# A change to a kernel

A Trainium2 kernel in raw Bass. Each change is traced through the code before it is run; then its result is given, and at the end why.

## The inputs

From the reference program:

~~~python
kernel_name = 'mk_seq_preln_d1_jaxref_r4_95ad8f'
~~~

The reference program's inputs, by name, type and shape:

~~~text
L0_attn_hidden_states: float32 [1, 2048, 512]
L0_attn_Wq: float32 [512, 512]
L0_attn_Wk: float32 [512, 512]
L0_attn_Wv: float32 [512, 512]
L0_attn_Wb: float32 [512, 8]
L0_attn_conv_q: float32 [512, 4]
L0_attn_conv_k: float32 [512, 4]
L0_attn_conv_v: float32 [512, 4]
L0_attn_norm_w: float32 [64]
L0_attn_Wo: float32 [512, 512]
L0_ffn_gate_w: float32 [16, 512]
L0_ffn_expert_up_w: float32 [16, 704, 512]
L0_ffn_expert_down_w: float32 [16, 512, 352]
L0_ffn_shared_up_w: float32 [1408, 512]
L0_ffn_shared_down_w: float32 [512, 704]
~~~

## The kernel

This version passes the check below. Parts that the changes do not touch are left out, as marked.

~~~python
from contextlib import ExitStack
import concourse.bass as bass
from concourse import mybir
F32 = mybir.dt.float32
I32 = mybir.dt.int32
ALU = mybir.AluOpType
ACT = mybir.ActivationFunctionType
AX = mybir.AxisListType
P = 128
T, D = 2048, 512
H, DH = 8, 64
NT = T // P
DC = D // P
HH = H // 2
TAPS = 4
HALO = TAPS - 1
E = 16
# ... lines 18 to 31 left out
HB = C // 2
# ... lines 33 to 43 left out
TPG = GN // P
# ... lines 45 to 77 left out
def local_routing(dve, link, linked, lg, z, sc, rank, sel, mx, sm, gs, grank, gsel, tri, pa, pb, s_z, s_e, s_sel, lo, n, part):
# ... lines 79 to 88 left out
    def ties_of_earlier(m, k):
        b = pb[:, 0:m * k * k].rearrange("p (t e j) -> p t e j", e=k, j=k)
        link(dve.tensor_tensor(b, b, tri[:, 0:k, 0:k].unsqueeze(1).to_broadcast([P, m, k, k]), ALU.mult))
    def count(out, m, k):
        link(dve.tensor_tensor(pa[:, 0:m * k * k], pa[:, 0:m * k * k], pb[:, 0:m * k * k], ALU.add))
# ... lines 94 to 109 left out
    if part == 2:
        linked()
        beats(gs[:, at, :], pa, G, ALU.is_gt)
        beats(gs[:, at, :], pb, G, ALU.is_equal)
# ... lines 114 to 124 left out
    if 4 <= part < 4 + ranks:
        four = slice(lo + TPG * ((part - 4) // 2), lo + TPG * ((part - 4) // 2) + TPG)
        linked()
        if part % 2 == 0:
            beats(sc[:, four, :], pa, E, ALU.is_gt)
            beats(sc[:, four, :], pb, E, ALU.is_equal)
# ... lines 131 to 147 left out
def least(eng, sem, n):
    if n > 0:
        eng.wait_ge(sem, n)
def attention(nc, es, x_d, wq_d, wk_d, wv_d, wb_d, cq_d, ck_d, cv_d, nw_d, wo_d, gw_d, shu_d, shd_d, region, wsh,
# ... lines 152 to 154 left out
    def sem(name):
        return es.enter_context(nc.semaphore(name))
# ... lines 157 to 181 left out
    wb, cw, nw = sb("wb", [P, DC, H]), sb("cw", [P, 3 * DC, TAPS]), sb("nw", [P, 1])
# ... lines 183 to 188 left out
    th, sk, ske, rk, rs, hb, ssq = (sb(n, [P, 2 * H]) for n in ("th", "sk", "ske", "rk", "rs", "hb", "ssq"))
    sqk = [sb(f"sqk{i}", [P, 2 * H]) for i in range(2)]
    ng = [sb(f"ng{i}", [P, 2 * H]) for i in range(4)]
    qe = [sb(f"qe{i}", [P, 2 * H]) for i in range(4)]
    vh = [sb(f"vh{i}", [P, D]) for i in range(VH_RING)]
    NP = [sb(f"NP{i}", [P, H * C]) for i in range(NP_RING)]
    TT = [sb(f"TT{i}", [P, H * C]) for i in range(TT_RING)]
    PT = [sb(f"PT{i}", [P, H * C]) for i in range(2)]
    LX, LT = route["keep"][:, 0:HB * HB], route["keep"][:, HB * HB:2 * HB * HB]
    xg, sa, ssg = sh["xg"], sh["sa"], sh["ssg"]
    s_wup, s_wdn, s_xgl, s_sgp, s_sup, s_ssg, s_sa, s_sdn, s_sacc = (sh[n] for n in (
        "w_up", "w_down", "xg_loaded", "gate_psum", "up_psum", "silu", "gated", "down_psum", "added"))
    pa, pb, zc = sb("prod_a", [P, 1024]), sb("prod_b", [P, 1024]), sb("zc", [P, 256])
    Wt = sb("Wt", [P, H * HB])
    Rs, Us, S = sb("Rs", [P, D]), sb("Us", [P, D]), sb("S", [P, HH * DH])
    osb, osq = [sb(f"osb{i}", [P, D]) for i in range(2)], sb("osq", [P, D])
    so, ro = sb("so", [P, H]), sb("ro", [P, H])
    oT = sb("oT", [P, DC, P])
    x2r, x2n = [sb(f"x2r{i}", [P, D]) for i in range(2)], [sb(f"x2n{i}", [P, D]) for i in range(2)]
    st2, mv2, r2, nm2 = sb("st2", [P, 6]), sb("mv2", [P, 2]), sb("r2", [P, 1]), sb("nm2", [P, 1])
    x2g = sb("x2g", [P, DC, P])
    nd_d = dram("gram_blocks", (NT, 4 * H, HB * HB))
    vd_d, td_d = dram("inverse_turned", (DC, P, HB * HB)), dram("inverse_rows", (DC, P, HB * HB))
    def bank(name, n=1):
        return es.enter_context(nc.psum_tensor(name, [P, n, D], F32))
    pProj, pS, pT0, pT1, pG, pC = bank("pProj"), bank("pS"), bank("pT0"), bank("pT1"), bank("pG", 2), bank("pC", 2)
    s_xl, s_no, s_la, s_x2l, s_x2s, s_xns, s_shl, s_shs = ([sem(f"{n}{i}") for i in range(2)] for n in (
# ... lines 216 to 224 stand in the diff
     s_x2Tp, s_x2g, s_lgp, s_lg, s_QS, s_hb, s_ske, s_ng, c_dve, c_pool, c_conv) = (sem(n) for n in (
         "ln1_stats", "ln1_rstd", "xn_ready", "xnT_psum", "xnT_ready", "beta_psum", "tanh_done", "proj_psum", "raw_ready",
         "halo_ready", "conv_done", "silu_done", "k_tok_psum", "k_tok_ready", "k_squared", "k_sums",
         "q_tok_psum", "q_squared", "q_sums", "v_tok_psum", "v_ready", "coefs", "q_coefs", "gram_psum", "gram_scaled",
         "P_psum", "P_ready", "inverse_done", "W_psum", "W_ready", "X_psum", "X_ready", "TT_scaled",
         "R_psum", "R_ready", "U_psum", "U_ready", "O_psum", "O_ready", "S_psum", "S_ready", "o_squared", "o_sums",
         "on_ready", "oT_psum", "oT_ready", "y_psum", "x2_ready", "ln2_stats", "ln2_rstd", "x2n_ready",
         "x2nT_psum", "x2nT_ready", "logit_psum", "logits_ready", "QS_psum", "beta_halves", "k_sums_eps", "ng_ready", "dve_chain", "pool_chain", "conv_chain"))
    def pair_ok(p):
        return 0 <= p < PAIRS
    def opening(u, s):
        return SLOTS * (u + 6) + s
    def place(p, i):
        if p >= 2:
            return 3 * DC * p + i
        return DC * p + i if i < DC else 2 * DC * (p + 1) + i - DC
    def chunk(n):
        if n >= 6 * DC:
            return divmod(n, 3 * DC)
        if n < 2 * DC:
            return divmod(n, DC)
        p, i = divmod(n - 2 * DC, 2 * DC)
        return p, i + DC
    EARLY = 9 * DC
    INVERT = 21
    ROUTE_AT, ROUTE_PARTS = (NT - TPG + 2, 2), 5 + 2 * (NG - 1)
    def tile_ok(t):
        return 0 <= t < NT
# ... lines 253 to 271 left out
    def heads_of(ap, t, w=DH):
        one = ap[:, H * (t % 2):H * (t % 2) + H]
# ... lines 274 to 279 left out
        whole = buf[:, :] if len(buf.shape) == 2 else buf
        return bass.AP(whole.tensor, whole.offset + off, [list(whole.ap[0])] + [list(d) for d in dims])
    with nc.Block() as block:
        @block.sync
        def _(sp):
            xv = x_d.rearrange("b (t p) d -> (b t) p d", p=P)
            av, nv = acc_d.rearrange("(t p) d -> t p d", p=P), x2n_d.rearrange("(t p) d -> t p d", p=P)
            ov = out.rearrange("b (t p) d -> (b t) p d", p=P)
            rows = xs_d.rearrange("(q p) (c n) -> q p c n", p=P, c=DC)
            zeroed = [0]
            def load_x(t):
                least(sp, s_xTp, t - 1)
                sp.dma_start(xin[t % 2][:, :], xv[t]).then_inc(s_xl[t % 2], 16)
            def store_gram(t):
                sp.wait_ge(s_N, t + 1)
                for b in range(4):
                    lane = nd_d[t][H * b:H * b + H, :].rearrange("g (i k) -> i g k", k=HB)
                    sp.dma_start(lane, block_rows(NP[t % NP_RING], b)[:, :, HB * (b % 2):HB * (b % 2) + HB])\
                        .then_inc(s_no[t % 2], 16)
            def load_lanes(t):
                b = t // 4
                sp.wait_ge(s_no[t % 2], 64 * (t // 2 + 1))
                least(sp, s_I, b - 1)
# ... lines 303 to 310 stand in the diff
                    lanes = slice(4 * H * (t % 4) + H * b, 4 * H * (t % 4) + H * b + H)
                    at = slice(HB * (b % 2), HB * (b % 2) + HB)
                    sp.dma_start(block_rows(TT[t % TT_RING], b)[:, :, at],
                                 vd_d[t // 4][lanes, :].rearrange("g (j i) -> j g i", i=HB)).then_inc(s_tt[t % TT_RING], 16)
                    if b % 2 == 0:
                        sp.dma_start(block_rows(NP[t % NP_RING], b)[:, :, 0:HB],
                                     td_d[t // 4][lanes, :].rearrange("g (i k) -> i g k", k=HB))\
                            .then_inc(s_tt[t % TT_RING], 16)
            def load_shared_up(i):
                cols_ = slice(0, 5 * P) if i == 0 else slice(5 * P, UPCOLS)
                sp.dma_start(wsh["up"][:, :, cols_], shu_d.rearrange("(c p) n -> p c n", p=P)[:, :, cols_]).then_inc(s_wup[i], 16)
            def load_shared_down():
                for i in range(2):
                    sp.dma_start(wsh["down"][EDGE * i:EDGE * i + EDGE, 0, :], shd_d[0:EDGE, :]).then_inc(s_wdn, 16)
                sp.dma_start(wsh["down"][:, 1:UNITS, :], shd_d[EDGE:SI, :].rearrange("(c p) n -> p c n", p=P)).then_inc(s_wdn, 16)
            def load_group(gr):
                sp.wait_ge(s_xts, 16 * TPG * (gr + 1))
                for i in range(TPG):
                    sp.dma_start(xg[gr % 2][:, :, P * i:P * i + P],
                                 xT_d[TPG * gr + i].rearrange("p (c n) -> p c n", c=DC)).then_inc(s_xgl[gr % 2], 16)
            def load_sums(j):
                sp.wait_ge(s_x2s[j % 2], 16 * (j // 2 + 1))
                sp.dma_start(sq[j % 2][:, :], av[j]).then_inc(s_shl[j % 2], 16)
            def zero_rows():
                if zeroed[0] < NQ:
                    sp.dma_start(rows[zeroed[0]], zeros[:, :].unsqueeze(1).to_broadcast([P, DC, RW // DC])).then_inc(s_zeroed, 16)
# ... lines 337 to 339 left out
            order = ((1, wk_d), (2, wv_d), (0, wq_d))
            sp.dma_start(w3[:, 1], wk_d.rearrange("(c p) n -> p c n", p=P)).then_inc(s_w3[1], 16)
            sp.dma_start(wb[:, :, :], wb_d.rearrange("(c p) n -> p c n", p=P)).then_inc(s_wload, 16)
            for i, w in enumerate((cq_d, ck_d, cv_d)):
                sp.dma_start(cw[:, DC * i:DC * i + DC, :], w.rearrange("(c p) n -> p c n", p=P)).then_inc(s_wload, 16)
            for i, w in order[1:]:
                sp.dma_start(w3[:, i], w.rearrange("(c p) n -> p c n", p=P)).then_inc(s_w3[i], 16)
            for i in range(2):
                sp.dma_start(nw[DH * i:DH * i + DH, :], nw_d.rearrange("(p o) -> p o", o=1)).then_inc(s_wo, 16)
            sp.dma_start(wo[:, :, :], wo_d.rearrange("(c p) n -> p c n", p=P)).then_inc(s_wo, 16)
            sp.dma_start(gw[:, :, :], gw_d.rearrange("(c p) n -> p c n", p=P)).then_inc(s_wo, 16)
            sp.wait_ge(s_const, 5)
            sp.wait_ge(s_init, TT_RING)
            for u in range(FIRST, LAST):
                even = u % 2 == 0
                for s in range(SLOTS):
                    if s == 0:
                        p = (u + 8) // 2
                        if even and pair_ok(p) and p > 0:
                            load_x(2 * p)
                            load_x(2 * p + 1)
                        if tile_ok(u - 2):
# ... lines 362 to 384 stand in the diff
                        v = u - 2
                        sp.wait_ge(s_x2n, v + 1)
                        sp.dma_start(nv[v], x2n[v % 2][:, :]).then_inc(s_xns[v % 2], 16)
                        sp.wait_ge(s_x2g, v + 1)
                        sp.dma_start(xT_d[v], x2g[:, :, :]).then_inc(s_xts, 16)
                    if s == 3 and tile_ok(u):
                        least(sp, s_x2n, u - 1)
                        least(sp, s_x2s[u % 2], 16 * (u // 2))
                        sp.dma_start(x2r[u % 2][:, :], xv[u]).then_inc(s_x2l[u % 2], 16)
# ... lines 394 to 405 stand in the diff
                        load_shared_up(0)
                    if u == 11 and s == 0:
                        sp.wait_ge(s_silu, 3 * DC * PAIRS)
                        load_group(0)
                    if u == 12 and s == 0:
                        load_shared_up(1)
                    if u == 13 and s == 0:
                        load_shared_down()
                        load_group(1)
                    if u == 12 and s == 0:
                        sp.wait_ge(s_kss, NT)
                        sp.wait_ge(s_qss, NT)
                        for j in range(2):
                            load_sums(j)
                    for j in range(EARLY_TILES):
                        if fill_slot(u, s) == event_slot(down_end(j)) + 1:
                            sp.wait_ge(s_sacc, j + 1)
                            sp.dma_start(ov[j], sq[j % 2][:, :]).then_inc(s_shs[j % 2], 16)
# ... lines 424 to 430 stand in the diff
                sp.wait_ge(s_x2s[par], 16 * NT // 2)
                sp.wait_ge(s_xns[par], 16 * NT // 2)
                sp.wait_ge(s_shs[par], 16 * EARLY_TILES // 2)
                sp.wait_ge(s_xgl[par], 16 * TPG)
            sp.wait_ge(s_xts, 16 * NT)
            sp.wait_ge(s_zeroed, 16 * NQ)
        @block.gpsimd
        def _(pool):
            links = [0]
            def link(ins):
                ins.then_inc(c_pool, 1)
                links[0] += 1
                pool.wait_ge(c_pool, links[0])
            pool.memset(ident[:, :], 0.0).then_inc(s_const, 1)
            pool.memset(causal[:, :], 1.0).then_inc(s_const, 1)
            pool.memset(zeros[:, :], 0.0).then_inc(s_const, 1)
            pool.memset(nhalf[:, :], -0.5).then_inc(s_zero, 1)
            pool.memset(raw[:, :, 0:HALO], 0.0).then_inc(s_halo, 3)
            pool.wait_ge(s_const, 3)
            pool.affine_select(out=ident[:, :], in_=ident[:, :], compare_op=ALU.not_equal, fill=1.0,
                               base=0, pattern=[[-1, P]], channel_multiplier=1).then_inc(s_const, 1)
            for c in range(2):
                link(pool.affine_select(out=causal[cols(c, C), :], in_=causal[cols(c, C), :], compare_op=ALU.is_ge, fill=0.0,
                                        base=0, pattern=[[1, C]], channel_multiplier=-1))
            pool.memset(nhalf[:, :], -0.5).then_inc(s_const, 1)
            pool.memset(route["tri"][:, :, :], 1.0).then_inc(s_zero, 1)
            pool.wait_ge(s_zero, 2)
            pool.affine_select(out=route["tri"][:, :, :], in_=route["tri"][:, :, :], compare_op=ALU.is_gt, fill=0.0,
                               base=0, pattern=[[1, E], [-1, E]], channel_multiplier=0).then_inc(s_zero, 1)
            pool.wait_ge(s_const, 5)
# ... lines 461 to 490 left out
            def o_norm(t):
# ... lines 492 to 495 left out
                link(pool.tensor_tensor(ro[:, :], ro[:, :], qe[t // 2 % 4][:, H * (t % 2):H * (t % 2) + H], ALU.add))
                link(pool.tensor_tensor(ro[:, :], ro[:, :], nhalf[:, 0:H], ALU.pow))
                o = by_head(osb[t % 2][:, :])
                pool.tensor_tensor(o, o, ro[:, :].unsqueeze(2).to_broadcast([P, H, DH]), ALU.mult).then_inc(s_on, 1)
# ... lines 500 to 506 left out
            for u in range(FIRST, LAST):
                even = u % 2 == 0
                for s in range(SLOTS):
                    if s == 0:
                        if tile_ok(u):
                            scale_inverse(u)
                        if tile_ok(u - 2):
                            rstd2(u - 2)
                        if not even and pair_ok((u + 7) // 2) and u != -5:
                            rstd1((u + 7) // 2)
                    if s == 1 and tile_ok(u - 1):
# ... lines 518 to 528 left out
                    if s == 0 and not even and pair_ok((u + 5) // 2) and u != -3:
                        beta_halves((u + 5) // 2)
                    if s == 2 and not even and pair_ok((u + 5) // 2) and u != -3:
                        k_lengths((u + 5) // 2)
                    if s == 2 and even and pair_ok((u + 6) // 2) and u + 6 > 2:
                        halo((u + 6) // 2, 2)
                    if s == 4 and even and pair_ok((u + 4) // 2) and u != -4:
                        q_coefs((u + 4) // 2)
                    if s == 5 and not even and pair_ok((u + 7) // 2) and u + 7 > 2:
# ... lines 538 to 540 left out
        def _(act):
# ... lines 542 to 552 left out
            def tanh(p):
                act.wait_ge(s_bp, p + 1)
                least(act, s_hb, p)
                act.activation(th[:, :], pT0[:, 0, 0:2 * H], ACT.Tanh, scale=0.5).then_inc(s_th, 1)
# ... lines 557 to 590 left out
            def w_copy(t):
                act.wait_ge(s_Wp, t + 1)
                least(act, s_Xp, t)
                for c in range(2):
                    r = slice(C * c, C * c + HB)
                    act.activation(Wt[r, :], pT1[r, 0, 0:H * HB], ACT.Copy).then_inc(s_W, 1)
            def x_copy(t):
                act.wait_ge(s_Xp, t + 1)
                for c in range(2):
                    r = slice(C * c, C * c + HB)
                    act.activation(TT[t % TT_RING][r, :].rearrange("p (g n) -> p g n", n=C)[:, :, HB:C],
                                   pT1[r, 0, 0:H * HB].rearrange("p (g n) -> p g n", n=HB), ACT.Copy).then_inc(s_X, 1)
# ... lines 603 to 629 left out
            def x2T_copy(t):
                act.wait_ge(s_x2Tp, t + 1)
                least(act, s_lgp, t)
                least(act, s_xts, 16 * t)
# ... lines 634 to 645 left out
            act.wait_ge(s_wload, 4 * 16)
            act.wait_ge(s_S0, 1)
            for u in range(FIRST, LAST):
                even = u % 2 == 0
                pk = (u + 6) // 2
                old = (u + 4) // 2
                new = (u + 7) // 2
                for s in range(SLOTS):
                    if tile_ok(u) and s in (2, 5):
                        s_copy(u, s // 3)
                        o_copy(u, s // 3)
                    if even and pair_ok(pk):
                        raw_copy(3 * DC * pk + s)
                    if not even and pair_ok((u + 5) // 2):
                        raw_copy(3 * DC * ((u + 5) // 2) + SLOTS + s)
                    if tile_ok(u) and s in (1, 4):
                        u_copy(u, s // 3)
                    if tile_ok(u) and s == 0:
                        x_copy(u)
                    if even and s == 0 and pair_ok(pk) and pk != 1:
# ... lines 666 to 676 left out
                    if even and s == 1 and pair_ok(old):
                        silu(3 * DC * old + 10)
                        silu(3 * DC * old + 11)
                    if even and s in (3, 5) and pair_ok(pk):
                        for g in range(2):
                            silu(3 * DC * pk + s - 3 + g)
                    if not even and s in (1, 3, 5) and pair_ok((u + 5) // 2):
                        for g in range(2):
                            silu(3 * DC * ((u + 5) // 2) + 3 + s + g)
                    if even and s in (2, 3) and pair_ok(old) and old > 0:
                        q_squares(2 * old + s - 2)
                    if not even and pair_ok((u + 5) // 2) and s in (0, 1) and u != -3:
                        k_rows(u + 5 + s)
                    if not even and pair_ok(new) and new != 1:
# ... lines 691 to 694 left out
                    if s == 0 and tile_ok(u - 1):
                        o_square(u - 1)
                    if s == 1 and tile_ok(u - 2):
                        make_x2n(u - 2)
                    if s == 2 and tile_ok(u - 2):
                        x2T_copy(u - 2)
                    if s == 3 and tile_ok(u - 1):
                        oT_copy(u - 1)
                    if s == 5 and tile_ok(u + 1):
# ... lines 704 to 710 left out
        def _(pe):
# ... lines 712 to 727 left out
            def betas(p):
                pe.wait_ge(s_xnT, 2 * p + 2)
                if p == 0:
                    pe.wait_ge(s_wload, 4 * 16)
                if p == 1:
                    pe.wait_ge(s_ksq, 2)
                for h in range(2):
                    for k in range(DC):
                        mm = pe.matmul(pT0[:, 0, H * h:H * h + H], xnT[p % 2][:, k, cols(h, P)], wb[:, k, :],
# ... lines 737 to 782 left out
            def gram(t, u):
                p = t // 2
                least(pe, s_N, t)
                if t % 2 == 0:
                    least(pe, s_PT, capped(u + 2))
                for n in range(HH):
                    for c in range(2):
                        for f in range(2):
                            kk = kq[p % KQ_RING][half(f), n, tok(t, c)]
                            mm = pe.matmul(pG[cols(c, C), f, cols(n)], kk, kk, start=True, stop=True)
                mm.then_inc(s_G, 1)
# ... lines 794 to 802 left out
            def merge_w(t):
                pe.wait_ge(s_tt[t % TT_RING], 96 * (t // TT_RING + 1))
                least(pe, s_x2, t - 1)
                for g in range(H):
# ... lines 807 to 811 left out
            def merge_x(t):
                pe.wait_ge(s_W, 2 * t + 2)
                for g in range(H):
# ... lines 815 to 865 left out
            def out_proj(t):
                pe.wait_ge(s_oT, t + 1)
                if t == 0:
                    pe.wait_ge(s_wos, DC)
# ... lines 870 to 922 left out
            def shared_down_edge(j):
                gr, i = divmod(j, TPG)
                rows = slice(EDGE * (j % 2), EDGE * (j % 2) + EDGE)
                if i == 0:
                    pe.wait_ge(s_edge, gr + 1)
# ... lines 928 to 952 left out
            pe.wait_ge(s_const, 5)
            pe.wait_ge(s_S0, 1)
# ... lines 955 to 957 left out
            mm.then_inc(s_zS, 1)
            for u in range(FIRST, LAST):
                even = u % 2 == 0
                pk = (u + 6) // 2
                pq = (u + 5) // 2
                old = (u + 4) // 2
                new = (u + 7) // 2
                for s in range(SLOTS):
                    if tile_ok(u) and s in (0, 3):
                        hop_r(u, s // 3)
                    if tile_ok(u) and s in (2, 5):
                        hop_o(u, s // 3)
                    if s == 1 and tile_ok(u + 1):
                        scores(u + 1)
                    if even and pair_ok(pk):
                        project(3 * DC * pk + s)
                    if not even and pair_ok(pq):
                        project(3 * DC * pq + SLOTS + s)
                    if tile_ok(u) and s in (1, 4):
# ... lines 977 to 981 left out
                    if opening(u, s) in (10, 11):
                        kT(opening(u, s) - 8)
                    if opening(u, s) in (9, 11, 13, 15):
                        gram((opening(u, s) - 9) // 2, u)
                    if opening(u, s) in (14, 15):
                        vT_turn(opening(u, s) - 14)
                    if opening(u, s) in (18, 19):
                        qT(opening(u, s) - 18)
                    if s == 0:
                        if tile_ok(u):
                            merge_x(u)
                        if even and pair_ok(pk) and pk != 1:
                            betas(pk)
                        if not even and pair_ok(pq) and pq != 1:
                            kT(2 * pq)
                    if s == 1:
                        if not even and pair_ok(pq) and pq != 1:
                            kT(2 * pq + 1)
                        if tile_ok(u - 3):
                            gate(u - 3)
                    if s == 2:
                        if tile_ok(u - 2):
# ... lines 1004 to 1016 stand in the diff
                        if tile_ok(u - 1):
                            out_proj(u - 1)
                        if even and pair_ok(old) and old > 0:
# ... lines 1020 to 1032 stand in the diff
        @block.vector
        def _(dve):
            links, convs = [0], [0]
            def link(ins):
                ins.then_inc(c_dve, 1)
                links[0] += 1
            def linked():
                dve.wait_ge(c_dve, links[0])
            def ln1_stats(p):
                least(dve, s_r1, p)
                for i in range(2):
                    dve.wait_ge(s_xl[i], 16 * (p + 1))
                    link(dve.bn_stats(st1[:, i, :], xin[i][:, :]))
                linked()
                for i in range(2):
                    dve.bn_aggr(mv1[:, i, :], st1[:, i, :]).then_inc(s_st1, 1)
            def conv(g):
                dve.wait_ge(s_raw, 2 * (g + 2))
                for j in range(TAPS - 1):
                    if j:
                        dve.wait_ge(c_conv, convs[0])
                    for h in range(2):
                        i = chunk(g + h)[1]
# ... lines 1056 to 1064 left out
            def k_sums(t):
                dve.wait_ge(s_ksq, t + 1)
                least(dve, s_ske, t // 2)
                dve.tensor_reduce(sk[:, cols(t % 2, H)], by_head(sq[t % 2][:, :]), AX.X, ALU.add).then_inc(s_kss, 1)
# ... lines 1069 to 1079 left out
            def q_sums(t):
                dve.wait_ge(s_qsq, t + 1)
                least(dve, s_qe, t // 2)
                dve.tensor_reduce(ssq[:, cols(t % 2, H)], by_head(sq[t % 2][:, :]), AX.X, ALU.add).then_inc(s_qss, 1)
            def make_v(t):
# ... lines 1085 to 1087 left out
                dve.tensor_tensor(by_head(vh[t % VH_RING][:, :]), by_head(pT0[:, 0, :]),
                                  sqk[t // 2 % 2][:, cols(t % 2, H)].unsqueeze(2).to_broadcast([P, H, DH]), ALU.mult)\
                   .then_inc(s_vh, 1)
            def scale_gram(t):
                dve.wait_ge(s_G, t + 1)
                dve.wait_ge(s_ng, t // 2 + 1)
                least(dve, s_Xp, t - NP_RING + 1)
                dve.tensor_tensor(half_major(NP[t % NP_RING][:, :]), two_banks(pG), heads_of(ng[t // 2 % 4], t), ALU.mult)\
                   .then_inc(s_N, 1)
# ... lines 1097 to 1125 left out
            def seed(b, i):
                M = LA[b % 2]
                if i == 1:
                    link(dve.tensor_copy(grid(LX, 1, (264, 4)), grid(M, 32, (264, 4))))
# ... lines 1130 to 1132 left out
                link(dve.tensor_tensor(prod, grid(M, 32 * i, (264, 4), (0, i), (1, i)),
                                       grid(LX, 0, (264, 4), (32, i), (1, i)), ALU.mult))
                linked()
                link(dve.tensor_reduce(grid(LX, i, (264, 4), (32, i)), prod, AX.X, ALU.add))
            def turn_blocks():
                linked()
                link(dve.tensor_copy(grid(LT, 0, (264, 4), (32, 8), (1, 8)), grid(LX, 0, (264, 4), (1, 8), (32, 8))))
            def eight_z(b, m):
                M, r = LA[b % 2], 16 * m * 33
                link(dve.tensor_tensor(grid(pa, 512 * m, (64, 8), (8, 8), (1, 8)), grid(M, r + 8 * 32, (0, 8), (32, 8), (1, 8)),
                                       grid(LX, r, (32, 8), (0, 8), (1, 8)), ALU.mult))
            def eight_t(m):
                r = 16 * m * 33 + 8 * 33
                link(dve.tensor_tensor(grid(pa, 512 * m, (64, 8), (8, 8), (1, 8)), grid(LT, r, (32, 8), (0, 8), (1, 8)),
# ... lines 1147 to 1150 left out
            def eight_rows(m):
                r = 16 * m * 33 + 8 * 32
                link(dve.tensor_reduce(grid(LT, r, (32, 8), (1, 8)), grid(pa, 512 * m, (64, 8), (8, 8), (1, 8)), AX.X, ALU.add))
            def turn_eight(m):
                r = 16 * m * 33
                link(dve.tensor_copy(grid(LX, r + 8, (32, 8), (1, 8)), grid(LT, r + 8 * 32, (1, 8), (32, 8))))
            Z_PARTS = ((0, 4, 0, 16), (4, 4, 4, 12), (8, 8, 8, 8))
            T_PARTS = ((0, 8, 8), (8, 4, 12), (12, 4, 16))
            def z_mult(b, part, buf):
                c, n, lo, w = Z_PARTS[part]
                link(dve.tensor_tensor(grid(buf, 0, (16 * w, n), (w, 16), (1, w)),
                                       grid(LA[b % 2], 16 * 32 + lo, (0, n), (32, 16), (1, w)),
                                       grid(LX, 32 * c + lo, (32, n), (0, 16), (1, w)), ALU.mult))
            def z_sum(part, buf):
                c, n, lo, w = Z_PARTS[part]
                link(dve.tensor_reduce(grid(zc, 16 * c, (1, 16 * n)), grid(buf, 0, (w, 16 * n), (1, w)), AX.X, ALU.add))
            def t_mult(part, buf):
                i, n, w = T_PARTS[part]
                link(dve.tensor_tensor(grid(buf, 0, (16 * w, n), (w, 16), (1, w)),
                                       grid(LT, (16 + i) * 32 + 16, (32, n), (0, 16), (1, w)),
                                       grid(zc, 0, (0, n), (16, 16), (1, w)), ALU.mult))
            def t_sum(part, buf):
                i, n, w = T_PARTS[part]
                link(dve.tensor_reduce(grid(LT, (16 + i) * 32, (32, n), (1, 16)),
                                       grid(buf, 0, (16 * w, n), (w, 16), (1, w)), AX.X, ALU.add))
# ... lines 1176 to 1181 stand in the diff
                if part == 1:
# ... lines 1183 to 1192 stand in the diff
                    eight_t(0)
                    eight_t(1)
                    linked()
                    eight_rows(0)
                    eight_rows(1)
# ... lines 1198 to 1225 stand in the diff
                    dve.tensor_copy(grid(LX, 16, (32, 16), (1, 16)), grid(LT, 16 * 32, (1, 16), (32, 16))).then_inc(s_I, 1)
            def shared_gated(n):
                c = n % UNITS
                if c == 0:
                    least(dve, s_sdn, TPG * (n // UNITS))
                if n == 0:
                    dve.wait_ge(s_vtp, NT)
                    dve.wait_ge(s_silu, 3 * DC * PAIRS)
                dve.wait_ge(s_ssg, n + 1)
                if c:
                    dve.wait_ge(s_sup, ups_until(n))
                    dve.tensor_tensor(sa[:, c, :], ssg[n % 2][:, :], pT0[:, 0, :], ALU.mult).then_inc(s_sa, 1)
                else:
                    dve.wait_ge(s_sgp, n + 1)
                    dve.tensor_tensor(edge_cols(sa[0:EDGE, 0, :], 0), edge_cols(ssg[n % 2][0:EDGE, :], 0),
                                      edge_cols(pT0[EDGE:P, 0, :], 0), ALU.mult).then_inc(s_edge, 1)
                    dve.tensor_tensor(edge_cols(sa[EDGE:P, 0, :], 1), edge_cols(ssg[n % 2][0:EDGE, :], 1),
                                      edge_cols(pT0[EDGE:P, 0, :], 1), ALU.mult).then_inc(s_sa, 1)
            def shared_sums(j):
                dve.wait_ge(s_shl[j % 2], 16 * (j // 2 + 1))
                dve.wait_ge(s_sdn, j + 1)
                dve.tensor_tensor(sq[j % 2][:, :], sq[j % 2][:, :], (pProj, pT0)[j % 2][:, 0, :], ALU.add).then_inc(s_sacc, 1)
# ... lines 1248 to 1253 stand in the diff
                              route["sm"], route["gs"], route["grank"], route["gsel"], route["tri"], pa, pb,
                              route["s_z"], route["s_e"], route["s_sel"], 0, NT - TPG, part)
            dve.memset(S[:, :], 0.0).then_inc(s_S0, 1)
            link(dve.memset(LX[:, :], 0.0))
            link(dve.memset(LT[:, :], 0.0))
            linked()
            link(dve.memset(grid(LX, 0, (33, HB)), 1.0))
            link(dve.memset(grid(LT, 0, (33, HB)), 1.0))
            linked()
            for i in range(TT_RING):
                dve.memset(TT[i][:, :], 0.0).then_inc(s_init, 1)
            dve.wait_ge(s_wload, 4 * 16)
            dve.wait_ge(s_const, 5)
            for u in range(FIRST, LAST):
                even = u % 2 == 0
                pk = (u + 6) // 2
                pq = (u + 5) // 2
                old = (u + 4) // 2
                g0 = 3 * DC * (pk if even else pq)
                for s in range(SLOTS):
                    if s in (0, 3) and tile_ok(u):
# ... lines 1275 to 1282 stand in the diff
                        if s == 5 and old > 0:
                            make_v(2 * old)
                    if not even and s == 0 and pair_ok((u + 3) // 2) and u + 3 > 0:
                        make_v(2 * ((u + 3) // 2) + 1)
                    if opening(u, s) == 0:
                        ln1_stats(1)
                    if opening(u, s) in (11, 12):
                        k_sums(opening(u, s) - 9)
                        if opening(u, s) == 12:
                            coefs(1)
                    if opening(u, s) in (14, 16):
                        scale_gram((opening(u, s) - 10) // 2)
                    if opening(u, s) in (14, 15):
                        make_v(opening(u, s) - 14)
                    if opening(u, s) in (19, 20):
                        q_sums(opening(u, s) - 19)
                    if s == 1 and tile_ok(u - 1):
                        o_sums(u - 1)
                    if s == 2 and tile_ok(u + 1):
                        mask_scores(u + 1)
                    if even and pair_ok(pk) and s in (2, 4):
                        conv(g0 + s - 2)
                    if not even and pair_ok(pq):
                        if s in (1, 2) and pq != 1:
# ... lines 1307 to 1314 stand in the diff
                        logits(u - 3)
                    if s == 5 and tile_ok(u - 1):
                        make_x2(u - 1)
                    if s == 5 and even and pair_ok(pk + 1) and pk + 1 != 1:
# ... lines 1319 to 1328 stand in the diff
                    for j in range(EARLY_TILES):
                        if fill_slot(u, s) == event_slot(down_end(j)):
                            shared_sums(j)
                    part = SLOTS * (u - ROUTE_AT[0]) + s - ROUTE_AT[1]
                    if 0 <= part < ROUTE_PARTS:
                        route_local(part)
                    if u == -1 and s == 1:
                        dve.wait_ge(s_wo, 4 * 16)
                        for c in range(DC):
                            dve.tensor_scalar(wo[:, c, :], wo[:, c, :], nw[:, 0:1], None, ALU.mult).then_inc(s_wos, 1)
NE = E + 2
NQ = K * T // P + E - 1
assert NQ % 2 == 1
NS = 3
def routing(nc, es, counts, scratch, lg, xall, pos, qslot, qexp, tiles_to, s_pos, s_read, s_routed, route, s_xall):
    def sb(name, shape, dt=F32):
        return es.enter_context(nc.sbuf_tensor(name, shape, dt))
    used = [0]
    def part(*shape):
        size = 1
        for n in shape:
            size *= n
# ... lines 1351 to 1355 left out
    pa, pb = both[:, 0:TPG * E * E], both[:, TPG * E * E:]
    cmp_ = part(NT, E)
    before, ones = part(P), part(P)
# ... lines 1359 to 1388 left out
    def route_dve(dve):
# ... lines 1390 to 1399 left out
        for step in range(7):
            local_routing(dve, mark, marked, lg, route["z"], sc, rank, sel, route["mx"], route["sm"], route["gs"],
                          route["grank"], route["gsel"], route["tri"], pa, pb, route["s_z"], route["s_e"], s_sel,
# ... lines 1403 to 1445 left out
def experts(nc, es, wup_d, wdn_d, xs_d, acc_d, x2n_d, xT_d, lg, pos, qslot, qexp, tiles_to, wsh, route, sh, out):
# ... lines 1447 to 1451 left out
    def sem(name):
        return es.enter_context(nc.semaphore(name))
# ... lines 1454 to 1471 left out
    s_w, s_accl, s_id = sem("weights_loaded"), sem("acc_loaded"), sem("ident_ready")
    s_xall, s_ups, s_edge = sem("x2n_loaded"), sem("up_copied"), sem("edge_even2")
    s_xgl, s_sgp, s_sup, s_ssg, s_sa, s_sdn, s_sacc = (sh[n] for n in (
        "xg_loaded", "gate_psum", "up_psum", "silu", "gated", "down_psum", "added"))
    s_scat = [sem(f"rows_scattered{i}") for i in range(2)]
    s_xl, s_ml = [sem(f"slots_loaded{i}") for i in range(2)], [sem(f"slot_meta{i}") for i in range(2)]
    s_add, s_ex, s_base = sem("rows_added"), sem("meta_taken"), sem("base_stored")
    s_xT, s_gp, s_g, s_up, s_a, s_aT, s_yp, s_y = (sem(n) for n in (
# ... lines 1480 to 1502 left out
    s_pos, s_read, s_routed = sem("pos_ready"), sem("counts_read"), sem("routed")
    route_act, route_pool, route_pe, route_dve = routing(nc, es, pD[0], w[:, 2], lg, xall, pos, qslot, qexp, tiles_to,
                                                         s_pos, s_read, s_routed, route, s_xall)
    with nc.Block() as block:
# ... lines 1507 to 1627 left out
        def _(dve):
            def gated(n):
# ... lines 1630 to 1634 left out
                else:
                    dve.wait_ge(s_sdn, TPG * (n // UNITS))
                    dve.wait_ge(s_sgp, n + 1)
                    dve.tensor_tensor(edge_cols(sa[0:EDGE, 0, :], 0), edge_cols(ssg[n % 2][0:EDGE, :], 0),
                                      edge_cols(pU[n % 2][EDGE:P, :], 0), ALU.mult).then_inc(s_edge, 1)
# ... lines 1640 to 1691 left out
        def _(pe):
# ... lines 1693 to 1708 left out
            def down(j):
                gr, i = divmod(j, TPG)
                if i == 0:
                    if gr > 1:
                        pe.wait_ge(s_edge, gr - 1)
# ... lines 1714 to 1764 left out
def program(nc, x, wq, wk, wv, wb, cq, ck, cv, nw, wo, gw, wup, wdn, shu, shd, out):
    with ExitStack() as es:
# ... lines 1767 to 1775 left out
        keep = es.enter_context(nc.sbuf_tensor("route_keep", [P, 2 * HB * HB], F32))
        def sem(name):
            return es.enter_context(nc.semaphore(name))
        sh = {"xg": [region[:, XG_AT + DC * GN * i:XG_AT + DC * GN * (i + 1)].rearrange("p (c n) -> p c n", c=DC)
# ... lines 1780 to 1782 left out
              "w_up": [sem(f"shared_up_w{i}") for i in range(2)], "w_down": sem("shared_down_w"),
              "xg_loaded": [sem(f"xg_loaded{i}") for i in range(2)], "gate_psum": sem("shared_gate_psum"),
              "up_psum": sem("shared_up_psum"), "silu": sem("shared_silu"), "gated": sem("shared_gated"),
              "down_psum": sem("shared_down_psum"), "added": sem("shared_added")}
        route = {"keep": keep, "s_z": sem("z_ready"), "s_e": sem("exp_done"), "s_sel": sem("sel_ready")}
# ... lines 1788 to 1794 left out
        route["tri"] = es.enter_context(nc.sbuf_tensor("tri", [P, E, E], F32))
# ... lines 1796 to 1831 left out
~~~

## The check

Each version is built for the chip and then run in the instruction-level simulator with its race detector on. The run must end, and the outputs must be finite and agree with the reference within bounds. A version can fail by a data race, a semaphore race, a deadlock, NaN or inf, wrong values, a read of memory that it has not written, or a refusal by the build. The simulator fills memory that was never written with NaN and refuses most reads of bytes that still belong to an earlier tile.

## Change 1, to the kernel above

~~~diff
--- before.py
+++ after.py
@@ -216,9 +216,9 @@
         "x_loaded", "gram_stored", "gram_lanes", "x_again", "x2_stored", "x2n_stored", "shared_x2_loaded", "shared_stored"))
     s_tt = [sem(f"inverse_loaded{i}") for i in range(TT_RING)]
     s_w3 = [sem(f"proj_w_loaded{i}") for i in range(3)]
-    (s_wload, s_wo, s_const, s_zero, s_init, s_S0, s_zS, s_wos, s_zeroed, s_vo, s_xts, s_edge) = (sem(n) for n in (
+    (s_wload, s_wo, s_const, s_zero, s_init, s_S0, s_zS, s_wos, s_zeroed, s_vf, s_vo, s_xts, s_edge) = (sem(n) for n in (
         "w_loaded", "wo_loaded", "consts", "zeros_ready", "tables_ready", "S_started", "S_psum_zero", "wo_scaled",
-        "slots_zeroed", "inverse_stored", "x2nT_stored", "edge_even"))
+        "slots_zeroed", "inverse_first_stored", "inverse_stored", "x2nT_stored", "edge_even"))
     (s_st1, s_r1, s_xn, s_xTp, s_xnT, s_bp, s_th, s_proj, s_raw, s_halo, s_conv, s_silu, s_ktp, s_ktc, s_ksq, s_kss,
      s_qtp, s_qsq, s_qss, s_vtp, s_vh, s_coef, s_qe, s_G, s_N, s_Pp, s_PT, s_I, s_Wp, s_W, s_Xp, s_X, s_TT,
      s_Rp, s_R, s_Up, s_U, s_Op, s_O, s_Sp, s_S, s_osq, s_so, s_on, s_oTp, s_oT, s_yp, s_x2, s_st2, s_r2, s_x2n,
@@ -303,8 +303,11 @@
                 sp.dma_start(LA[b % 2][4 * H * (t % 4):4 * H * (t % 4) + 4 * H, :], nd_d[t]).then_inc(s_la[b % 2], 16)
             def store_inverse(b):
                 sp.wait_ge(s_I, b + 1)
-                sp.dma_start(vd_d[b], LX[:, :]).then_inc(s_vo, 16)
-                sp.dma_start(td_d[b], LT[:, :]).then_inc(s_vo, 16)
+                sp.dma_start(vd_d[b][0:4 * H, :], LX[0:4 * H, :]).then_inc(s_vf, 16)
+                sp.dma_start(td_d[b][0:4 * H, :], LT[0:4 * H, :]).then_inc(s_vf, 16)
+            def store_others(b):
+                sp.dma_start(vd_d[b][4 * H:P, :], LX[4 * H:P, :]).then_inc(s_vo, 16)
+                sp.dma_start(td_d[b][4 * H:P, :], LT[4 * H:P, :]).then_inc(s_vo, 16)
             def load_inverse(t):
                 least(sp, s_Up, 2 * (t - TT_RING) + 2)
                 for b in range(4):
@@ -362,23 +365,28 @@
                             v = u - 2
                             sp.wait_ge(s_x2, v + 1)
                             sp.dma_start(av[v], x2r[v % 2][:, :]).then_inc(s_x2s[v % 2], 16)
-                    if s == 0 and even and tile_ok(u + 4) and u + 4 != 2:
-                        load_lanes(u + 4)
-                    if s == 1 and even and tile_ok(u + 5) and u + 5 != 3:
+                    if s == 4 and not even and u > -3 and tile_ok(u + 5):
                         store_gram(u + 5)
-                    if s == 2 and even and tile_ok(u + 5) and u + 5 != 3:
+                    if s == 5 and not even and u > -3 and tile_ok(u + 6):
                         load_lanes(u + 5)
-                    if s == 5 and not even and tile_ok(u + 5) and u + 5 != 2:
-                        store_gram(u + 5)
+                        store_gram(u + 6)
+                    if s == 0 and even and u >= 0 and tile_ok(u + 5):
+                        load_lanes(u + 5)
+                    if opening(u, s) in (11, 13):
+                        store_gram((opening(u, s) - 11) // 2)
+                    if opening(u, s) in (12, 14):
+                        load_lanes((opening(u, s) - 12) // 2)
                     if opening(u, s) in (15, 17):
                         store_gram((opening(u, s) - 11) // 2)
                     if opening(u, s) in (16, 18):
                         load_lanes((opening(u, s) - 12) // 2)
                     if opening(u, s) == INVERT + 8:
                         store_inverse(0)
-                        sp.wait_ge(s_vo, 32)
+                        sp.wait_ge(s_vf, 32)
                         load_inverse(0)
                     if opening(u, s) == INVERT + 9:
+                        store_others(0)
+                        sp.wait_ge(s_vo, 32)
                         for t in range(1, 4):
                             load_inverse(t)
                     if s == 2 and tile_ok(u - 2):
@@ -394,12 +402,14 @@
                     if s >= 4 and u % 4 == 3 and tile_ok(u + 1) and u + 1 > 0:
                         if s == 4:
                             store_inverse((u + 1) // 4)
-                            sp.wait_ge(s_vo, 32 * ((u + 1) // 4 + 1))
+                            sp.wait_ge(s_vf, 32 * ((u + 1) // 4 + 1))
                             load_inverse(u + 1)
                         else:
+                            store_others((u + 1) // 4)
+                            sp.wait_ge(s_vo, 32 * ((u + 1) // 4 + 1))
                             for t in range(u + 2, u + 5):
                                 load_inverse(t)
-                    if u == 10 and s == 1:
+                    if u == 10 and s == 3:
                         sp.wait_ge(s_proj, 3 * DC * PAIRS)
                         sp.wait_ge(s_bp, PAIRS)
                         sp.wait_ge(s_xTp, NT)
@@ -424,7 +434,7 @@
                             if j + 2 < EARLY_TILES:
                                 sp.wait_ge(s_shs[j % 2], 16 * (j // 2 + 1))
                                 load_sums(j + 2)
-                    if u >= 0 and not (u % 4 == 3 and s >= 2):
+                    if u >= 0 and not (u % 4 == 3 and s >= 2) and not (u % 4 == 1 and s >= 4) and not (u % 4 == 2 and s < 1):
                         zero_rows()
             assert zeroed[0] == NQ
             for par in range(2):
@@ -1004,13 +1014,13 @@
                             x2T(u - 2)
                         if even and pair_ok(old) and old > 0:
                             qT(2 * old)
+                        if not even and pair_ok(pq) and pq >= 2:
+                            gram(2 * pq, u)
                     if s == 3:
                         if tile_ok(u - 1):
                             oT_turn(u - 1)
                         if even and pair_ok(old) and old > 0:
                             qT(2 * old + 1)
-                        if not even and pair_ok(pq) and pq >= 2:
-                            gram(2 * pq, u)
                         if not even and pair_ok(new) and new != 1:
                             xT(2 * new)
                     if s == 4:
@@ -1020,13 +1030,13 @@
                             vT_turn(2 * old)
                         if not even and pair_ok(new) and new != 1:
                             xT(2 * new + 1)
+                        if not even and pair_ok(pq) and pq >= 2:
+                            gram(2 * pq + 1, u)
                     if s == 5:
                         if tile_ok(u + 1):
                             merge_w(u + 1)
                         if even and pair_ok(old) and old > 0:
                             vT_turn(2 * old + 1)
-                        if not even and pair_ok(pq) and pq >= 2:
-                            gram(2 * pq + 1, u)
                     for piece in range(FILL * fill_slot(u, s), FILL * fill_slot(u, s) + FILL):
                         if 0 <= piece < EARLY_MM:
                             shared_piece(piece)
@@ -1176,6 +1186,7 @@
             def inverse(b, part):
                 if part == 0:
                     dve.wait_ge(s_la[b % 2], 64 * (b // 2 + 1))
+                    least(dve, s_vf, 32 * b)
                     least(dve, s_vo, 32 * b)
                     for i in range(1, 5):
                         seed(b, i)
@@ -1183,10 +1194,10 @@
                     for i in range(5, 8):
                         seed(b, i)
                     turn_blocks()
+                if part == 2:
                     linked()
                     eight_z(b, 0)
                     eight_z(b, 1)
-                if part == 2:
                     eight_sum(zc[:, 0:128])
                 if part == 3:
                     linked()
@@ -1198,28 +1209,29 @@
                     linked()
                     turn_eight(0)
                     turn_eight(1)
+                if part == 4:
                     linked()
                     z_mult(b, 0, pa)
-                if part == 4:
                     z_mult(b, 1, pb)
+                if part == 5:
                     linked()
                     z_sum(0, pa)
-                if part == 5:
+                    z_sum(1, pb)
                     linked()
                     z_mult(b, 2, pa)
-                    z_sum(1, pb)
+                if part == 6:
                     linked()
                     z_sum(2, pa)
                     linked()
                     t_mult(0, pa)
-                if part == 6:
                     t_mult(1, pb)
+                if part == 7:
                     linked()
                     t_sum(0, pa)
-                if part == 7:
+                    t_sum(1, pb)
+                if part == 8:
                     linked()
                     t_mult(2, pa)
-                    t_sum(1, pb)
                     linked()
                     t_sum(2, pa)
                     linked()
@@ -1248,6 +1260,7 @@
             def route_local(part):
                 if part == 0:
                     dve.wait_ge(s_zero, 3)
+                    dve.wait_ge(s_vf, 32 * (NT // 4))
                     dve.wait_ge(s_vo, 32 * (NT // 4))
                     dve.wait_ge(s_lg, NT - TPG)
                 local_routing(dve, link, linked, lg, route["z"], route["sc"], route["rank"], route["sel"], route["mx"],
@@ -1275,8 +1288,8 @@
                         residual(u, s // 3)
                     if even and pair_ok(old):
                         if s == 0:
-                            if old != 1:
-                                scale_gram(2 * old + 1)
+                            if old == 0:
+                                scale_gram(1)
                             conv(3 * DC * old + 10)
                         if s in (3, 4) and old > 0:
                             q_sums(2 * old + s - 3)
@@ -1307,8 +1320,10 @@
                             k_sums(2 * pq + s - 1)
                             if s == 2:
                                 coefs(pq)
-                        if s == 4 and pq != 1:
-                            scale_gram(2 * pq)
+                        if s == 4 and pq == 0:
+                            scale_gram(0)
+                        if s in (3, 5) and pq > 1:
+                            scale_gram(2 * pq + s // 4)
                         if s in (0, 2, 4):
                             conv(g0 + 4 + s)
                     if s == 1 and tile_ok(u - 3):
@@ -1319,10 +1334,12 @@
                         ln1_stats(pk + 1)
                     if INVERT <= opening(u, s) < INVERT + 8:
                         inverse(0, opening(u, s) - INVERT)
-                    if u % 4 == 2 and s >= 2 and 0 < (u + 2) // 4 < NT // 4:
-                        inverse((u + 2) // 4, s - 2)
+                        if opening(u, s) == INVERT + 7:
+                            inverse(0, 8)
+                    if u % 4 == 2 and s >= 1 and 0 < (u + 2) // 4 < NT // 4:
+                        inverse((u + 2) // 4, s - 1)
                     if u % 4 == 3 and s < 4 and 0 < (u + 1) // 4 < NT // 4:
-                        inverse((u + 1) // 4, 4 + s)
+                        inverse((u + 1) // 4, 5 + s)
                     for n in range(EARLY_UNITS):
                         if fill_slot(u, s) == event_slot(up_end(n)):
                             shared_gated(n)
~~~

### Trace

1. Hunks in order.
- Semaphores: `s_vf` is added beside `s_vo`.
- `store_inverse` now stores rows 0:4H of LX and LT on `s_vf`; the new `store_others` stores rows 4H:P on `s_vo`.
- SP schedule: `store_gram`/`load_lanes` move for tiles 4 and up, tiles 0 and 1 go through `opening`, and the inverse waits split (`vd_d`, `td_d`, `s_no`, `s_la`).
- SP: the later batches split in the same way; the u == 10 load moves from s 1 to s 3.
- SP: `zero_rows` is skipped in three more slots of every four u.
- PE: `gram` moves from s 3 and 5 to s 2 and 4 (pG).
- DVE: `inverse` waits on `s_vf` and is regrouped into nine parts (pa, pb, zc, LX, LT).
- DVE: `route_local` also waits on `s_vf`.
- DVE: `scale_gram` moves to s 3 and 5 (NP, `s_N`).
- DVE: the calls of `inverse` now cover parts 0 to 8.

2. Split stores. H = 8, so 4H = 32. `load_inverse(4b)` uses lanes `4*H*(t % 4) + H*b`, rows 0 to 31 in all, exactly what `s_vf` covers. Tiles 4b+1 to 4b+3 use rows 32 to 127, covered by `store_others`. Each batch adds 32 to each semaphore, and SP waits for 32*(b+1) in full, as the Trainium skill's DMA page requires of a DMA count. Does `store_others` lack an `s_I` wait? SP has already passed `sp.wait_ge(s_I, b + 1)` in `store_inverse`, so it issues afterwards. Reuse of LX and LT in batch b+1 waits for both 32*(b+1) counts; routing's reuse waits for 128 on both. The split closes.

3. Tile coverage on SP, with `opening = 6*(u+6)+s`. Openings 11, 13, 15, 17 store tiles 0 to 3; 12, 14, 16, 18 load their lanes. At u = -1: s 4 stores tile 4, s 5 loads lanes 4 and stores 5; at u = 0, s 0 lanes 5 load. A middle trip, u = 5: stores 10 and 11, lanes 11 at u = 6. Last: u = 9 stores 14 and 15, lanes 15 at u = 10; u = 11 fails `tile_ok(16)`. Every tile is handled once.
On `s_no`, tile 6 is stored only after `load_lanes(4)` has waited for its whole count, so increments of one parity do not mix before a wait.

4. `gram` and `scale_gram`. At odd u with pq = (u+5)//2 ≥ 2: gram(u+5) at s 2, scale at s 3, gram(u+6) at s 4, scale at s 5. `2 * pq + s // 4` gives 0 for s = 3 and 1 for s = 5. The early ones are 0 at u = -5, 1 at u = -4 (old == 0), then 2 and 3 at openings 14 and 16. Thus `s_N` rises in tile order.
PE's gram(u+6) waits `s_N` ≥ u+6, produced by the DVE at s 3.
The even gram waits `s_PT` ≥ capped(u+2); mask_scores(u+1) is in DVE slot 2 and its scores are in PE slot 1. The printed DVE work ahead of that mask consumes PE work of slots 0 and 1. No circle is visible. Order against scores on PE is unchanged: scores, even gram, odd gram.
kT for both tiles is at s 0 and 1, still ahead of gram at s 2.

5. `scale_gram` at s 3 needs `s_ng` ≥ pq+1. `coefs(pq)` is at DVE s 2 and Pool's `k_lengths(pq)` at s 2, both ahead of it. Pool's s 1 o_norm work uses DVE o_sums at s 1. This closes as far as printed.

6. Ring of NP: `least(dve, s_Xp, t - NP_RING + 1)`. For t = u+6 at s 5 of u, the wait is `s_Xp` ≥ u+7-NP_RING. With a ring of 6 or more it needs merge_x up to tile u, which PE did at s 0. With a ring of 5 it needs merge_x(u+1), behind `merge_w(u+1)` at s 5, which waits `s_x2` ≥ u, that is make_x2(u-1), placed after scale_gram in DVE slot 5. That would be a deadlock, first at u = 1 (t = 7). Previously the same tile was scaled at u+1, s 0, where 5 would do. The value of NP_RING is on a left-out line, so this place stays open; the printed lines show no fault in it.

7. `inverse`, hazard by hazard.
Part 2: linked, both eight_z, then `eight_sum`, whose body is left out. The previous text also had no printed `linked()` between eight_z and eight_sum, only a change of part, so any wait belongs to the unseen body; no verdict rests on it.
Part 3 ends with turn_eight; part 4 begins with linked, then z_mult 0 (pa) and 1 (pb).
Part 5: linked, z_sum of both, linked, z_mult 2 reuses pa after its reader finished.
Part 6: linked, z_sum 2, linked, t_mult 0 (pa) and 1 (pb); zc is complete, and pb's reader was waited on.
Part 7: linked, both t_sum. They write LT columns 0 to 15 while t_mult reads columns from 16, so they are disjoint.
Part 8: linked, t_mult 2, linked, t_sum 2, linked, final copy with `s_I`.
Sizes: 16*16*4 = 1024, 16*12*4 = 768 and 8*16*8 = 1024 all fit [P, 1024].
The Trainium skill's VectorE page warns that a same-engine read after write needs a semaphore; each printed pair has `linked()`.

8. Calls of `inverse`. Batch 0: openings 21 to 28 give parts 0 to 7, and part 8 also runs at 28; SP stores at 29. Later batches: u = 4b-2, s 1 to 5 give 0 to 4; u = 4b-1, s 0 to 3 give 5 to 8. SP stores at u = 4b-1, s 4.
Does part 0 at u = 4b-2, s 1 deadlock on `s_la`? Its last lanes, tile 4b+3, load at SP u = 4b-2, s 0, after store_gram(4b+3), which needs scale_gram at DVE u = 4b-3, s 5. That is earlier on the DVE. SP's `s_x2` wait there needs make_x2(u-2), also at DVE u-1, s 5. It closes.

9. `assert zeroed[0] == NQ`. Four u now give 24 - 4 - 2 - 1 = 17 calls. gate(u-3) for tile 15 needs u = 18, so u runs 0 to 18 at least: 68 + 6 + 4 + 5 = 83. NQ = 16K + 15: 79 at K = 4, which fits; K = 5 gives 95 and would fail. K is on a left-out line; the old count was 98 over the same u, so both would have passed before. A K of 4 or less is satisfied.

10. Load at u = 10, s 3: the counts it waits for (`s_proj`, `s_bp`, `s_xTp`) come from u ≤ 9, and `load_group(0)` follows at u = 11. The order on SP is kept. New operands are DMA slices at partitions 0 to 31 and 32 to 127; both are legal.

11. Weighing. No printed line gives a certain fault. The riskiest access is the earlier overwrite of NP by `scale_gram` at s 5: data safety is held by the `s_Xp` wait, while progress rests on an unseen ring size of at least 6. Next is the `zero_rows` count, resting on K. The new stores close on `s_vf` and `s_vo`. The forecast is a pass, with deadlock as the leading alternative.

Verdict before the run: it passes the check (chance of passing: 73 in 100).

### Result

The version passed the check. It also gave the right result on a Trainium2 chip.

## Why change 1 passed

A near version deadlocked:

~~~text
DeadlockException: Deadlock detected!
simulate(): machine quiescent with 41 timeline(s) still parked — deadlock:
  Core 0: DVE waits for PE, PE waits for DVE.
  The program has branches, so an instruction said to be still to come may never run.
  Core 0: DVE is stuck at 
~~~

From that version to this one:

~~~diff
--- before.py
+++ after.py
@@ -1289,4 +1289,6 @@
                     if even and pair_ok(old):
                         if s == 0:
+                            if old == 0:
+                                scale_gram(1)
                             conv(3 * DC * old + 10)
                         if s in (3, 4) and old > 0:
~~~

The count on `s_N` could most easily have broken. Change 1 schedules odd tiles from 5 up at s 5 of odd u, and openings 14 and 16 handle tiles 2 and 3. Tile 1 falls to `if old == 0:` and `scale_gram(1)`, reached at u = -4, s 0 (opening 12), after its gram at opening 11 and before PE's third gram at opening 13.

`gram(t, u)` waits `least(pe, s_N, t)`, and each `scale_gram` adds one. With tile 1 scaled, tile 2's gram finds `s_N` at 2.

The near version lacks those two lines. `s_N` then stays at 1 after tile 0, so `gram(2)` cannot start. `scale_gram(2)`, at opening 14, waits for `s_G` to reach t + 1 = 3, while only two grams have run. That is likely the pair behind "DVE waits for PE, PE waits for DVE"; the message is cut off before it names the instruction.

The deciding rule comes from the code: both waits are cumulative counts, so a tile left out of the schedule blocks every later tile.

The trace in hindsight. The forecast was right. Step 4 decided it: it listed tiles 0, 1, 2 and 3 at u = -5, u = -4 and openings 14 and 16, and concluded that `s_N` rises in tile order, which the near version breaks. 

Step 6 rested on the unseen `NP_RING`; the pass rules out the ring of 5 for which it derived a deadlock. Step 9 rested on the unseen K; the passing build settles that the assertion holds. Step 7 left the wait around `eight_sum` to an unseen body, and the run raised no race there. Step 5 depended partly on unseen Pool lines.

The final step ranked the ring and K as riskiest, though the near version shows tile 1's count to be a demonstrated danger.

To carry over. When a change moves a cumulative-count producer to new slots with separate start-up cases, list every tile index once, and check that each index's increment comes before the wait on it and before the other engine's next wait.
